# A change to a kernel

A Trainium2 kernel in Tile. Each change is traced through the code before it is run; then its result is given, and at the end why.

## The inputs

From the reference program:

~~~python
kernel_name = 'mk_conv_preact_d4_conv_nhwc128_e787d1'
~~~

The reference program's inputs, by name, type and shape:

~~~text
x: float32 [2, 128, 128, 128]
L0_conv_Wq: float32 [128, 128]
L0_conv_bq: float32 [128]
L0_conv_Wk: float32 [128, 128]
L0_conv_bk: float32 [128]
L0_conv_Wv: float32 [128, 128]
L0_conv_bv: float32 [128]
L0_conv_Wp: float32 [128, 128]
L0_conv_bp: float32 [128]
L0_conv_bias_table: float32 [2209, 4]
L1_conv_w1: float32 [128, 128, 16, 2]
L1_conv_w2: float32 [128, 128, 16, 2]
L1_conv_ff_w0: float32 [128, 512]
L1_conv_ff_b0: float32 [512]
L1_conv_ff_w1: float32 [512, 128]
L1_conv_ff_b1: float32 [128]
L1_conv_ln_g: float32 [128]
L1_conv_ln_b: float32 [128]
L2_conv_Wf: float32 [128, 128]
L2_conv_bf: float32 [128]
L2_conv_Wi: float32 [128, 128]
L2_conv_bi: float32 [128]
L2_conv_Wd: float32 [128, 128]
L2_conv_bd: float32 [128]
L2_conv_A_real: float32 [64, 7, 7]
L2_conv_A_imag: float32 [64, 7, 7]
L2_conv_B_real: float32 [64, 7, 7]
L2_conv_B_imag: float32 [64, 7, 7]
L3_conv_W_in: float32 [512, 128]
L3_conv_conv_w: float32 [256, 1, 3, 3]
L3_conv_conv_b: float32 [256]
L3_conv_x_proj_w: float32 [4, 40, 256]
L3_conv_dt_proj_w: float32 [4, 256, 8]
L3_conv_dt_proj_b: float32 [4, 256]
L3_conv_A_logs: float32 [1024, 16]
L3_conv_Ds: float32 [1024]
L3_conv_ln_w: float32 [256]
L3_conv_ln_b: float32 [256]
L3_conv_W_out: float32 [128, 256]
~~~

## The kernel

This version passes the check below. Parts that the changes do not touch are left out, as marked.

~~~python
import math
from contextlib import ExitStack, contextmanager
import numpy as np
import concourse.bass as bass
import concourse.tile as tile
from concourse import mybir
F32 = mybir.dt.float32
AF = mybir.ActivationFunctionType
ALU = mybir.AluOpType
PSUM = bass.MemoryType.PSUM
DRAM = bass.MemoryType.DRAM
P = 128
NB = 2
C = 128
HW = 128
NTOK = HW * HW
def cols_of(handle, n, offset=0):
    return bass.AP(handle.tensor, handle.offset + offset, [[1, P], [P, n // P]])
def rows_of(handle, n, offset=0):
    return bass.AP(handle.tensor, handle.offset + offset, [[0, P], [1, n]])
class Consts:
    def __init__(self, ctx, tc, ins):
        nc = tc.nc
        pool = ctx.enter_context(tc.tile_pool(name="consts", bufs=1))
        self.ident = pool.tile([P, P], F32, name="ident")
        nc.sync.dma_start(self.ident, ins["c_ident"])
# ... lines 27 to 32 left out
def rsqrt_of(nc, out, in_, eps, mhalf):
    nc.gpsimd.tensor_scalar(out, in_, eps, None, ALU.add)
    nc.gpsimd.tensor_tensor(out, out, mhalf, ALU.pow)
def group_affine(tc, cs, small, psum, stats, scale, shift, tag, ps_tag="gn_ps"):
# ... lines 37 to 46 left out
    nc.vector.scalar_tensor_tensor(var, dev, dev, mv[:, 1:2], ALU.mult, ALU.add)
# ... lines 48 to 52 left out
    nc.vector.tensor_scalar(shift, mean, scale, -1.0, ALU.mult, ALU.mult)
def halves_affine(tc, cs, small, psum, stats, scale, shift, tag):
    nc = tc.nc
    n = stats.shape[1] // 2
# ... lines 57 to 59 left out
    nc.vector.tensor_tensor(low, cs.group[:, 0:half], cs.group[:, half:P], ALU.add)
    nc.vector.tensor_scalar(low, low, 0.5, None, ALU.mult)
# ... lines 62 to 79 left out
    nc.vector.tensor_tensor(dev, dev, dev, ALU.mult)
    nc.vector.tensor_tensor(dev, dev, mv[:, :, 1], ALU.add)
# ... lines 82 to 84 left out
    nc.vector.tensor_scalar(shift, mean, scale, -1.0, ALU.mult, ALU.mult)
# ... lines 86 to 96 left out
        prev = last.get(i.engine)
        if prev is not None:
            tc.add_manual_dep(
                i, prev.name,
                mybir.DependencyInfo(mybir.DependencyClass.NoSync, mybir.DependencyReason.DATA),
                reason="in_order",
            )
        last[i.engine] = i
def layer0(tc, cs, ins, x, x1, stats1):
    nc = tc.nc
# ... lines 107 to 112 stand in the diff
        w = pool("l0_w", 1)
        one = pool("l0_one", 1)
        two = pool("l0_two", 2)
        three = pool("l0_three", 3)
        ps_s = pool("l0_ps_s", 1, space=PSUM)
        ps_t = pool("l0_ps_t", 2, space=PSUM)
        ps_o = pool("l0_ps_o", 1, space=PSUM)
        ps_m = pool("l0_ps_m", 1, space=PSUM)
        wt = {}
        for k in ("q", "k", "v", "p"):
            wt[k] = w.tile([P, P], F32, name=f"w{k}T")
            nc.sync.dma_start(wt[k], ins[f"w{k}T"])
        bcol = {}
# ... lines 126 to 146 stand in the diff
        nc.sync.dma_start(bprow, rows_of(ins["L0_conv_bp"], P))
        rowps = ps_m.tile([P, 512], F32, name="rowps", tag="misc")
        nc.tensor.matmul(rowps[:, 0:P], bvx, wt["p"], start=True, stop=True)
        rowb = w.tile([P, P], F32, name="rowb")
        nc.vector.tensor_tensor(rowb, rowps[:, 0:P], bprow, ALU.add)
# ... lines 152 to 158 stand in the diff
            xl = two.tile([P, 8, C], F32, name=f"xl_{b}_{blk}", tag="xl")
            nc.sync.dma_start(xl, x[b, blk * 8 : blk * 8 + 8].rearrange("r w c -> w r c"))
            stats[b, blk] = xl
        def stats_group(b, blk, g, ps, tag):
            xl = stats[b, blk]
            tps = ps.tile([P, 4, P], F32, name=f"xt_{b}_{blk}_{g}", tag=tag)
            for j in range(4):
                nc.tensor.transpose(tps[:, j, :], xl[:, 4 * g + j, :], cs.ident)
            nc.vector.bn_stats(stats[b][:, blk * 2 + g, :], tps.rearrange("p a b -> p (a b)"))
        def normalise(b):
            sc = one.tile([P, 1], F32, name=f"sc0_{b}", tag=f"sc0_{b}")
            sh = one.tile([P, 1], F32, name=f"sh0_{b}", tag=f"sh0_{b}")
            group_affine(tc, cs, two, ps_m, stats[b], sc, sh, f"l0_{b}", "misc")
            affine[b] = (sc, sh)
        def strip_load(b, k, half):
            r0 = 16 * k - 8 + 8 * half
            flip = r0 < 0 or r0 >= HW
            if flip:
                r0 = 1 if r0 < 0 else HW - 9
# ... lines 178 to 184 stand in the diff
            sc, sh = affine[b]
            tps = ps.tile([P, 4, P], F32, name=f"xq_{b}_{k}_{half}_{g}", tag=tag)
            for j in range(4):
# ... lines 188 to 211 stand in the diff
            for half in range(2):
                strip_load(b, k, half)
                for g in range(2):
                    strip_group(b, k, half, g, ps_t, "tps")
# ... lines 216 to 221 stand in the diff
            b, wh, ww = wins[m]
            r0, c0 = wh * WS, ww * WS
            v = held.setdefault(m, {})
            xres = two.tile([P, 2, C], F32, name=f"xres_{m}", tag="xres")
            for qt in range(2):
                nc.sync.dma_start(
                    xres[:, qt, :], x[b, r0 + 8 * qt : r0 + 8 * qt + 8, c0 : c0 + WS, :]
                )
            nc.gpsimd.tensor_tensor(
# ... lines 231 to 288 stand in the diff
        def biased(u, g, h):
            m, qt = divmod(u, 2)
            v = held[m]
            if g == 0 and h == 0:
                v["s", qt] = two.tile([P, NH, 1024], F32, name=f"s_{u}", tag="s")
# ... lines 294 to 302 stand in the diff
        def exponentials(u):
            m, qt = divmod(u, 2)
            v = held[m]
            s, nm = v["s", qt], v["nm", qt]
            nc.vector.tensor_tensor(nm[:, 2, :], nm[:, 0, :], nm[:, 1, :], ALU.min)
            for h in range(NH):
                nc.scalar.activation(
                    s[:, h, :], s[:, h, :], AF.Exp, bias=nm[:, 2, h : h + 1], scale=-1.0,
                    accum_out=v["sums"][:, qt, h : h + 1],
                )
        def turn(u, c):
# ... lines 314 to 316 left out
            if c == 0:
                v["pT", qt] = two.tile([P, NH, 8, P], F32, name=f"pT_{u}", tag="pT")
            tps = ps_t.tile([P, 4, P], F32, name=f"tps_{u}_{c}", tag="tps")
            for j in range(4):
                k0 = (4 * g + j) * P
                nc.tensor.transpose(tps[:, j, :], v["s", qt][:, h, k0 : k0 + P], cs.ident)
            dst = v["pT", qt][:, h, 4 * g : 4 * g + 4, :]
            if g == 0 and h < 3:
                nc.vector.tensor_copy(dst, tps)
            else:
                nc.scalar.copy(dst, tps)
        def outputs(u):
            m, qt = divmod(u, 2)
            v = held[m]
# ... lines 331 to 341 stand in the diff
            v = held[m]
            rec = two.tile([P, 2, NH], F32, name=f"rec_{m}", tag="rec")
            nc.vector.reciprocal(rec, v["sums"])
            recx = two.tile([P, 2, P], F32, name=f"recx_{m}", tag="recx")
            for qt in range(2):
                nc.gpsimd.tensor_copy(
                    recx[:, qt, :].rearrange("p (h d) -> p h d", d=HD),
                    rec[:, qt, :].unsqueeze(2).to_broadcast([P, NH, HD]),
                )
            v["recx"] = recx
        def spread(m):
# ... lines 353 to 361 stand in the diff
            v["rT"] = rT
        def weighted(m):
            v = held[m]
            aT = two.tile([P, 256], F32, name=f"aT_{m}", tag="aT")
            nc.vector.tensor_tensor(
                turned(aT), v["ops"].rearrange("p (a q) -> p a q", q=P),
                v["rT"].rearrange("p (a q) -> p a q", q=P), ALU.mult,
            )
            v["aT"] = aT
        def project(m):
            b, wh, ww = wins[m]
            r0, c0 = wh * WS, ww * WS
            v = held[m]
            pps = ps_m.tile([P, 512], F32, name=f"pps_{m}", tag="misc")
            for qt in range(2):
                nc.tensor.matmul(
                    pps[:, qt * P : (qt + 1) * P], v["aT"][:, qt * P : (qt + 1) * P], wt["p"],
# ... lines 379 to 381 left out
            nc.vector.tensor_tensor(
                xo, pps[:, 0:256].rearrange("p (a c) -> p a c", c=C), v["xres"], ALU.add
            )
            for qt in range(2):
                nc.sync.dma_start(
                    x1[b, r0 + 8 * qt : r0 + 8 * qt + 8, c0 : c0 + WS, :], xo[:, qt, :]
                )
            v["xo"] = xo
        def measure(m):
            b, wh, ww = wins[m]
            v = held.pop(m)
            xps = ps_m.tile([P, 512], F32, name=f"xps_{m}", tag="misc")
            for qt in range(2):
                nc.tensor.transpose(xps[:, qt * P : (qt + 1) * P], v["xo"][:, qt, :], cs.ident)
            nc.vector.bn_stats(stats1[b][:, wh * NW + ww, :], xps[:, 0:256])
        def background(u):
            m, qt = divmod(u, 2)
            b, wh, ww = wins[m]
            t = 2 * ww + qt
            k = wh + 2
            if k <= NW:
                if t in (0, 2):
                    strip_load(b, k, t // 2)
                if 1 <= t <= 4:
                    strip_group(b, k, (t - 1) // 2, (t - 1) % 2, ps_m, "misc")
# ... lines 407 to 410 left out
            if b + 1 < NB:
                if k <= NW:
                    if t == 11:
                        stats_load(b + 1, 2 * wh)
                    if t == 12:
                        stats_load(b + 1, 2 * wh + 1)
                    if 12 <= t:
                        j = t - 12
                        stats_group(b + 1, 2 * wh + j // 2, j % 2, ps_m, "misc")
                else:
# ... lines 421 to 423 left out
                        stats_load(b + 1, 15)
                    if 1 <= t <= 4:
                        stats_group(b + 1, 14 + (t - 1) // 2, (t - 1) % 2, ps_m, "misc")
                    if t == 6:
                        normalise(b + 1)
                    if t in (6, 8):
                        strip_load(b + 1, 0, (t - 6) // 2)
                    if 7 <= t <= 10:
                        strip_group(b + 1, 0, (t - 7) // 2, (t - 7) % 2, ps_m, "misc")
                    if t == 11:
# ... lines 434 to 439 stand in the diff
                stats_load(0, blk)
                for g in range(2):
                    stats_group(0, blk, g, ps_t, "tps")
# ... lines 443 to 453 stand in the diff
                ahead = 0 <= u + 1 < slots
                if qt == 1 and ahead and (m + 1) % (NW * NW) == 0 and m >= 0:
# ... lines 456 to 466 stand in the diff
                if first:
                    weighted(m - 1)
                if second:
                    reciprocals(m)
                if ahead:
                    scores(u + 1, 0)
                for i in range(4):
                    if ahead:
                        biased(u + 1, 0, i)
                    if live:
# ... lines 477 to 484 stand in the diff
                    scores(u + 1, 1)
                for i in range(4):
                    if ahead:
                        biased(u + 1, 1, i)
                    if live and i < 3:
                        turn(u, 5 + i)
                if qt == 0 and 0 <= m < len(wins):
# ... lines 492 to 507 stand in the diff
                    background(u)
def layer1(tc, cs, ins, x1, x2, stats1, stats2):
    nc = tc.nc
    NM, NCOMP, HID = 16, 32, 512
    with ExitStack() as ctx:
        pool = lambda name, bufs, **kw: ctx.enter_context(tc.tile_pool(name=name, bufs=bufs, **kw))
        w = pool("l1_w", 1)
        gtp = pool("l1_gt", 1)
        small = pool("l1_small", 2)
# ... lines 517 to 535 left out
        sc = w.tile([P, NB], F32, name="sc1")
        sh = w.tile([P, NB], F32, name="sh1")
        with tc.tile_pool(name="l1_gn_ps", bufs=1, space=PSUM) as gps:
            for b in range(NB):
                group_affine(tc, cs, small, gps, stats1[b], sc[:, b : b + 1], sh[:, b : b + 1], f"l1_{b}")
        sh0 = w.tile([P, NB], F32, name="sh1m0")
        nc.vector.tensor_scalar(sh0, sh, math.sqrt(HW), None, ALU.mult)
        for b in range(NB):
            gts = []
            with tc.tile_pool(name=f"l1_x_{b}", bufs=3) as xpool, \
                 tc.tile_pool(name=f"l1_f_{b}", bufs=2) as fpool, \
                 tc.tile_pool(name=f"l1_psa_{b}", bufs=2, space=PSUM) as psa:
                for d in range(2):
                    f = fpool.tile([P, 48, HW], F32, name=f"f_{b}_{d}", tag="f")
                    for blk in range(8):
                        n0 = blk * 16
                        xl = xpool.tile([P, 16, C], F32, name=f"xd_{b}_{d}_{blk}", tag="xd")
                        if d == 0:
                            nc.sync.dma_start(xl, x1[b, n0 : n0 + 16].rearrange("h w c -> w h c"))
                        else:
                            nc.sync.dma_start(xl, x1[b, :, n0 : n0 + 16, :])
                        for g in range(2):
# ... lines 558 to 562 left out
                            n1 = n0 + 8 * g
                            nc.scalar.activation(
                                f[:, :, n1 : n1 + 8].rearrange("c k n -> c n k"), fps,
                                AF.Copy, scale=sc[:, b : b + 1],
                            )
                    nc.vector.tensor_scalar(f[:, 0, :], f[:, 0, :], sh0[:, b : b + 1], None, ALU.add)
                    gm = fpool.tile([P, HW, NCOMP], F32, name=f"gm_{b}_{d}", tag="gm")
                    for k in range(NM):
                        wr, wi = wsp[d][:, :, k, 0], wsp[d][:, :, k, 1]
                        fr, fi, nfi = f[:, k, :], f[:, NM + k, :], f[:, 2 * NM + k, :]
                        mps = psa.tile([P, 2, HW], F32, name=f"mps_{b}_{d}_{k}", tag="mps")
# ... lines 574 to 581 left out
                    for g in range(8):
                        tps = psa.tile([P, 4, P], F32, name=f"gtp_{b}_{d}_{g}", tag="gtps")
                        for j in range(4):
                            n0 = 4 * (4 * g + j)
                            nc.tensor.transpose(
                                tps[:, j, :], gm[:, n0 : n0 + 4, :].rearrange("o n k -> o (n k)"), cs.ident
                            )
                        if g % 2:
                            nc.vector.tensor_copy(gt[:, 4 * g : 4 * g + 4, :], tps)
                        else:
                            nc.scalar.copy(gt[:, 4 * g : 4 * g + 4, :], tps)
                    gts.append(gt)
            with tc.tile_pool(name=f"l1_acc_{b}", bufs=1) as accp, \
                 tc.tile_pool(name=f"l1_m_{b}", bufs=2) as mp, \
                 tc.tile_pool(name=f"l1_psb_{b}", bufs=2, space=PSUM) as psb, \
                 tc.tile_pool(name=f"l1_psc_{b}", bufs=1, space=PSUM) as psc:
                acc = accp.tile([P, HW, HW], F32, name=f"acc_{b}")
                for d in (1, 0):
                    for g in range(32):
                        ips = psb.tile([P, 4, HW], F32, name=f"ips_{b}_{d}_{g}", tag="ips")
# ... lines 602 to 604 left out
                        if d == 1:
                            nc.scalar.copy(
                                acc[:, :, 4 * g : 4 * g + 4].rearrange("o h w -> o w h"), ips
                            )
                        else:
                            part = acc[:, 4 * g : 4 * g + 4, :]
                            nc.vector.tensor_tensor(part, part, ips, ALU.add)
                for tb in range(32):
# ... lines 613 to 616 left out
                    src = acc[:, 4 * tb : 4 * tb + 4, :].rearrange("o h w -> o (h w)")
                    for j in range(4):
                        hps = psb.tile([P, 512], F32, name=f"hps_{t}_{j}", tag="hps")
                        nc.tensor.matmul(hps, fw0[:, j * P : (j + 1) * P], src, start=True, stop=True)
                        nc.scalar.activation(h1[:, j, :], hps, AF.Relu, bias=fb0[:, j : j + 1])
                    ops = psb.tile([P, 4, C], F32, name=f"ops1_{t}", tag="ops1")
                    for r in range(4):
                        for j in range(4):
                            nc.tensor.matmul(
                                ops[:, r, :], h1[:, j, r * P : (r + 1) * P], fw1[:, j, :],
# ... lines 627 to 630 left out
                    nc.vector.tensor_tensor(h2, ops, wide(rows["ff_b1"]), ALU.add)
# ... lines 632 to 638 left out
                    for r in range(4):
                        nc.vector.tensor_scalar(
                            h2[:, r, :], h2[:, r, :], mv[:, r, 0:1], rstd[:, r : r + 1],
                            ALU.subtract, ALU.mult,
                        )
                    nc.gpsimd.tensor_tensor(xr, xr, wide(rows["ln_b"]), ALU.add)
                    nc.vector.tensor_tensor(h2, h2, wide(rows["ln_g"]), ALU.mult)
                    xo = mp.tile([P, 4, C], F32, name=f"xo1_{t}", tag="xo1")
                    nc.vector.tensor_tensor(xo, h2, xr, ALU.add)
                    xps = psc.tile([P, 4, P], F32, name=f"xps1_{t}", tag="xps1")
                    for r in range(4):
                        nc.tensor.transpose(xps[:, r, :], xo[:, r, :], cs.ident)
# ... lines 651 to 653 left out
                    nc.scalar.copy(xT, xps)
                    nc.sync.dma_start(x2[b, :, 512 * tb : 512 * tb + 512], xT)
def layer2(tc, cs, ins, x2, x3, stats2, stats3):
    nc = tc.nc
    HC = C // 2
    N = 512
    STEPS = HW * HW // (2 * N)
    with ExitStack() as ctx:
        pool = lambda name, bufs, **kw: ctx.enter_context(tc.tile_pool(name=name, bufs=bufs, **kw))
        w = pool("l2_w", 1)
        one = pool("l2_one", 1)
        two = pool("l2_two", 2)
        three = pool("l2_three", 3)
        wcat = w.tile([P, 3, C], F32, name="wcat")
        bcol = w.tile([P, 3, 2], F32, name="bcol")
        for j, k in enumerate("fid"):
            nc.scalar.dma_start(wcat[:, j, :], ins[f"L2_conv_W{k}"])
            h = ins[f"L2_conv_b{k}"]
            for p0 in (0, HC):
                nc.scalar.dma_start(
                    bcol[p0 : p0 + HC, j, :], bass.AP(h.tensor, h.offset, [[1, HC], [HC, 2]])
# ... lines 675 to 680 left out
        nc.vector.tensor_scalar(minus, cs.ident, -1.0, None, ALU.mult)
        ker = w.tile([P, 2, 2, HC], F32, name="ker")
        nc.gpsimd.memset(ker, 0.0)
        for j, k in enumerate("AB"):
# ... lines 685 to 690 left out
            nc.vector.tensor_scalar(ker[64:113, j, 1, :], ker[64:113, j, 1, :], -1.0, None, ALU.mult)
        aff = w.tile([P, 2, NB, 2], F32, name="aff")
        wg = w.tile([P, NB, 3, C], F32, name="wg")
        bias = w.tile([P, NB, 3, 2], F32, name="bias")
        with tc.tile_pool(name="l2_gn_ps", bufs=1, space=PSUM) as gps:
            for b in range(NB):
# ... lines 697 to 700 left out
                for r in range(2):
                    cols = slice(r * HC, (r + 1) * HC)
                    for p0 in (0, HC):
                        nc.tensor.matmul(
                            aps[p0 : p0 + HC, r, :], cs.ident[:, cols], st, start=True, stop=True
                        )
                        for j in range(3):
                            nc.tensor.matmul(
                                bps[p0 : p0 + HC, j, r : r + 1], wcat[:, j, cols], st[:, 1:2],
# ... lines 710 to 712 left out
                nc.vector.tensor_tensor(bias[:, b], bcol, bps, ALU.add)
                nc.vector.tensor_scalar(bias[:, b, 0], bias[:, b, 0], 2.0, None, ALU.add)
                nc.vector.tensor_scalar(wg[:, b], wcat, st[:, 0:1], None, ALU.mult)
# ... lines 716 to 718 left out
        halves = ((0, 0), (HC, 1))
        held = {}
# ... lines 721 to 727 left out
        def tile_of(i, name, shape, pl=one, tag=None):
            held.setdefault(i, {})[name] = t = pl.tile(shape, F32, name=f"{name}_{i}", tag=tag or f"l2{name}")
            return t
        D, W, H = [P, 2, NB, N], [P, NB, N], [P, N]
        def load(i):
            xT = tile_of(i, "xT", [P, NB, 2 * N], two)
            p0 = 2 * N * i
            for b in range(NB):
                nc.sync.dma_start(xT[:, b, :], x2[b, :, p0 : p0 + 2 * N])
            tab = tile_of(i, "tab", [P, 2 * N])
            nc.sync.dma_start(tab, ins["c_fft"][:, p0 : p0 + 2 * N])
        def load_halves(i):
            xh = tile_of(i, "xh", D, three)
            for q, h in halves:
                p0 = 2 * N * i + N * h
                for r in range(2):
                    nc.sync.dma_start(
                        xh[q : q + HC, r],
                        x2[:, r * HC : (r + 1) * HC, p0 : p0 + N].rearrange("b c n -> c b n"),
                    )
        def store(i):
            xh = held[i]["xh"]
            for q, h in halves:
                p0 = 2 * N * i + N * h
                for r in range(2):
                    nc.sync.dma_start(
                        x3[:, r * HC : (r + 1) * HC, p0 : p0 + N].rearrange("b c n -> c b n"),
                        xh[q : q + HC, r],
                    )
        def kernels(i, j, name):
            ps = tile_of(i, name, [P, 2, N], ps_a, "l2aps")
            for r in range(2):
                for q, h in halves:
                    nc.tensor.matmul(
                        ps[q : q + HC, r, :], ker[:, j, r, :], held[i]["tab"][:, h * N : (h + 1) * N],
# ... lines 763 to 765 left out
        def gate(i, j, r):
            ps = tile_of(i, f"g{j}{r}", W, ps_g, "l2gps")
            for b in range(NB):
                for q, h in halves:
# ... lines 770 to 773 left out
        def gated(i, j, r, out, func):
            for b in range(NB):
                A.activation(out[:, r, b], held[i][f"g{j}{r}"][:, b], func, bias=bias[:, b, j, r : r + 1])
        def front(i):
# ... lines 778 to 781 left out
            def a2():
                V.tensor_tensor(tile_of(i, "mag", H), h("sq")[:, 0], h("sq")[:, 1], ALU.add)
            def a3():
                A.activation(h("mag"), h("mag"), AF.Sqrt, bias=eps_col)
            def a4():
                V.tensor_scalar(tile_of(i, "rec", H), h("mag"), 1e-8, None, ALU.add)
# ... lines 788 to 791 left out
            def a7():
                V.scalar_tensor_tensor(h("rec"), h("mag"), 0.95, h("rec"), ALU.mult, ALU.mult)
            def a8():
                V.tensor_tensor(tile_of(i, "ar", [P, 2, N], two), h("aps"), over(h("rec"), 2), ALU.mult)
            def a9():
                A.activation(tile_of(i, "sq", [P, 2, N]), h("ar"), AF.Square)
            def a10():
                V.tensor_tensor(tile_of(i, "al", H, two), h("sq")[:, 0], h("sq")[:, 1], ALU.add)
                kernels(i, 1, "bps")
            def a11():
                A.copy(tile_of(i, "br", [P, 2, N]), h("bps"))
# ... lines 803 to 822 left out
            def d4(r):
                if r == 0:
                    tile_of(i, "up", D)
                A.activation(h("up")[:, r], h("e")[:, r], AF.Identity, bias=one_col)
# ... lines 827 to 830 left out
            def c5():
                V.scalar_tensor_tensor(h("e"), h("up"), -1.0, h("e"), ALU.add, ALU.subtract)
            def d6(r):
                ps = tile_of(i, f"sp{r}", W, ps_s, "l2sps")
                for b in range(NB):
                    nc.tensor.matmul(ps[:, b], cs.ident, h("s")[:, r, b], start=True, stop=False)
                    nc.tensor.matmul(ps[:, b], cs.ident, h("ln")[:, r, b], start=False, stop=False)
                    nc.tensor.matmul(ps[:, b], minus, h("e")[:, r, b], start=False, stop=True)
            def d7(r):
                V.scalar_tensor_tensor(h("ig")[:, r], h(f"sp{r}"), 0.1, h("ig")[:, r], ALU.mult, ALU.mult)
            def n1(r):
                if r == 0:
                    tile_of(i, "xn", D, tag="l2up")
                for b in range(NB):
                    A.activation(
                        h("xn")[:, r, b], h("xh")[:, r, b], AF.Identity,
                        scale=aff[:, r, b, 0:1], bias=aff[:, r, b, 1:2],
                    )
            def v1():
                V.tensor_tensor(tile_of(i, "v", D, two), h("xn"), both(h("br")[:, 0]), ALU.mult)
            def v2():
                V.tensor_tensor(h("xn"), h("xn"), both(h("br")[:, 1]), ALU.mult)
            def v3():
                V.tensor_tensor(h("v")[:, 0], h("v")[:, 0], h("xn")[:, 1], ALU.subtract)
            def v4():
                V.tensor_tensor(h("v")[:, 1], h("v")[:, 1], h("xn")[:, 0], ALU.add)
            def v5():
                V.tensor_tensor(h("v"), h("v"), h("ig"), ALU.mult)
            g = lambda j, r: (lambda: gate(i, j, r))
            k = lambda f, r: (lambda: f(r))
            return [
# ... lines 862 to 864 left out
                a8, g(0, 1), a9, k(n1, 0), k(f1, 1), a10, a11, k(n1, 1), v1, v2, v3, v4, v5,
            ]
        def back(i):
# ... lines 868 to 875 left out
            M, AD, SU = ALU.mult, ALU.add, ALU.subtract
            def last(r):
                ps = tile_of(i, f"xs{r}", W, ps_s, "l2sps")
                for n in range(NB):
                    nc.tensor.matmul(ps[:, n], cs.ident, v["xh"][:, r, n], start=True, stop=False)
                    nc.tensor.matmul(ps[:, n], cs.ident, v["hv"][:, r, n], start=False, stop=False)
                    nc.tensor.matmul(ps[:, n], cs.ident, v["m1"][:, r, n], start=False, stop=True)
                A.copy(v["xh"][:, r], ps)
# ... lines 884 to 948 left out
def layer3_conv(tc, cs, ins, x3, xs, xst, sc, sh):
# ... lines 950 to 952 left out
    with ExitStack() as ctx:
        pool = lambda name, bufs, **kw: ctx.enter_context(tc.tile_pool(name=name, bufs=bufs, **kw))
        w = pool("l3a_w", 1)
        two = pool("l3a_two", 2)
        three = pool("l3a_three", 3)
# ... lines 958 to 968 left out
        nc.vector.tensor_tensor(
            cw, cw, win.unsqueeze(1).to_broadcast([P, most, 256]), ALU.mult
        )
        for b in range(NB):
            for hg in range(4):
# ... lines 974 to 981 left out
                end = min(32 * hg + 33, HW)
                while r < end:
                    n = min(8, end - r)
                    xl = two.tile([P, 8, HW], F32, name=f"x3l_{b}_{hg}_{r}", tag="x3l")
                    nc.sync.dma_start(
                        xl[:, 0:n, :].rearrange("c r w -> c (r w)"), x3[b, :, r * HW : (r + n) * HW]
                    )
                    p0 = r - 32 * hg + 1
                    nc.scalar.activation(
                        xpad[:, p0 : p0 + n, 1:129], xl[:, 0:n, :], AF.Identity,
                        bias=sh[:, b : b + 1], scale=sc[:, b : b + 1],
                    )
                    r += n
                xw = []
                for e in range(2):
                    t = f"{b}_{hg}_{e}"
                    ep = slice(e * P, (e + 1) * P)
                    xz = three.tile([P, 34, 130], F32, name=f"xz_{t}", tag="xz")
                    nc.gpsimd.memset(xz[:, :, 0:1], 0.0)
                    nc.gpsimd.memset(xz[:, :, 129:130], 0.0)
                    for r in range(0, 34, 4):
                        n = min(4, 34 - r)
                        zps = ps_z.tile([P, 4, HW], F32, name=f"zps_{t}_{r}", tag="zps")
# ... lines 1005 to 1008 left out
                        nc.scalar.copy(xz[:, r : r + n, 1:129], zps[:, 0:n, :])
                    xwe = three.tile([P, 4, 32, 32], F32, name=f"xw_{t}", tag="xw")
                    xw.append(xwe)
                    for g in range(4):
                        cps = ps_c.tile([P, 8, HW], F32, name=f"cps_{t}_{g}", tag="cps")
# ... lines 1014 to 1035 left out
                for wg in range(4):
# ... lines 1037 to 1047 left out
                    for g in range(4):
                        tps = ps_t.tile([P, 2, 2, P], F32, name=f"xtps_{t}_{g}", tag="x3t")
# ... lines 1050 to 1061 left out
def layer3_scan(tc, cs, ins, xs, xst, yc, ys):
    nc = tc.nc
    NS, DR, NX, T = 16, 8, 40, 512
    with ExitStack() as ctx:
        pool = lambda name, bufs, **kw: ctx.enter_context(tc.tile_pool(name=name, bufs=bufs, **kw))
        w = pool("l3b_w", 1)
        one = pool("l3b_one", 1)
        two = pool("l3b_two", 2)
        three = pool("l3b_three", 3)
# ... lines 1071 to 1074 left out
        ps_m = pool("l3b_ps_m", 3, space=PSUM)
# ... lines 1076 to 1110 left out
        held = {}
# ... lines 1112 to 1122 left out
        def load_u(i):
# ... lines 1124 to 1127 left out
            if k % 2:
                cols = px.rearrange("(h t w) d -> w h t d", h=32, w=4)
# ... lines 1130 to 1171 left out
                ps = ps_m.tile([P, T], F32, name=f"dtps_{tag_of(i)}_{e}", tag="misc")
# ... lines 1173 to 1214 left out
        def spread(i):
# ... lines 1216 to 1220 left out
            for n in range(4):
                src = bass.AP(dd.tensor, dd.offset, [[T, 32], [32 * T, 8], [1, T]])
# ... lines 1223 to 1225 left out
            for n in range(4):
                src = bass.AP(cd.tensor, cd.offset + n * T, [[0, 32], [4 * T, 4], [1, T]])
                nc.sync.dma_start(cb[32 * n : 32 * n + 32], src)
            v["db"], v["cb"] = db, cb
        def turn(g):
            def f(i):
                v = held[i]
                tps = ps_m.tile([P, 2, 2, P], F32, name=f"dltps_{tag_of(i)}_{g}", tag="misc")
                for j in range(2):
                    for e in range(2):
                        p0 = (2 * g + j) * P
# ... lines 1237 to 1276 left out
        def unturn(g):
            def f(i):
# ... lines 1279 to 1284 left out
                tps = ps_m.tile([P, 2, 2, P], F32, name=f"ytps_{tag_of(i)}_{g}", tag="misc")
                for j in range(2):
                    for e in range(2):
                        p0 = (2 * g + j) * P
# ... lines 1289 to 1351 left out
        def sums(g):
# ... lines 1353 to 1355 left out
            if q == 0:
                v.setdefault("yps", {})[e] = ps_y.tile(
# ... lines 1358 to 1365 left out
        def tiles(g):
# ... lines 1367 to 1374 left out
            c0 = 8 * q + 4 * e
# ... lines 1376 to 1404 left out
        slots = 8 * len(parts)
# ... lines 1406 to 1425 left out
def layer3_out(tc, cs, ins, x3, ys, out, sc, sh):
    nc = tc.nc
    D = 256
    T = 4 * HW
    with ExitStack() as ctx:
        pool = lambda name, bufs, **kw: ctx.enter_context(tc.tile_pool(name=name, bufs=bufs, **kw))
        w = pool("l3c_w", 1)
        two = pool("l3c_two", 2)
# ... lines 1434 to 1443 left out
        held = {}
# ... lines 1445 to 1491 left out
        def weigh(m):
            v = held[m]
            yT = two.tile([P, 2, T], F32, name=f"yT_{m}", tag="yT")
            for e in range(2):
# ... lines 1496 to 1500 left out
                nc.scalar.activation(
                    yT[:, e, :], yps.rearrange("c r w -> c (r w)"), AF.Identity,
                    bias=lnb[:, e : e + 1], scale=lnw[:, e : e + 1],
# ... lines 1504 to 1506 left out
        def project(m):
            v = held.pop(m)
            b, it = divmod(m, 32)
            ops = ps.tile([P, 4, C], F32, name=f"ops3_{m}", tag="ops3")
# ... lines 1511 to 1526 left out
def program(tc, ins, out):
    nc = tc.nc
    with ExitStack() as ctx:
        dram = ctx.enter_context(tc.tile_pool(name="scratch", bufs=1, space=DRAM))
        cs = Consts(ctx, tc, ins)
        keep = ctx.enter_context(tc.tile_pool(name="keep", bufs=1))
# ... lines 1533 to 1545 left out
        sc = keep.tile([P, NB], F32, name="sc3")
        sh = keep.tile([P, NB], F32, name="sh3")
# ... lines 1548 to 1561 left out
    two = np.where(k == 0, 1.0, 2.0)
# ... lines 1563 to 1587 left out
def laid_out(inputs):
# ... lines 1589 to 1592 left out
    tab = g("L0_conv_bias_table")
# ... lines 1594 to 1624 left out
~~~

## The check

Each version is built for the chip and then run in the instruction-level simulator with its race detector on. The run must end, and the outputs must be finite and agree with the reference within bounds. A version can fail by a data race, a semaphore race, a deadlock, NaN or inf, wrong values, a read of memory that it has not written, or a refusal by the build. The simulator fills memory that was never written with NaN and refuses most reads of bytes that still belong to an earlier tile. Tile gives a tile its slot at its first write; tiles of one tag take their slots in the order in which the code first writes them, while other ready work may be reordered; a deadlock over slots is found when the kernel is built.

## Change 1, to the kernel above

~~~diff
--- before.py
+++ after.py
@@ -107,6 +107,7 @@
     NH, HD, WS, HS = 4, 32, 16, 8
     HP = HW + 2 * HS
     NW = HW // WS
+    NC = HP // WS
     qscale = HD ** -0.5
     with ExitStack() as ctx:
         pool = lambda name, bufs, **kw: ctx.enter_context(tc.tile_pool(name=name, bufs=bufs, **kw))
@@ -126,21 +127,19 @@
         for k in ("q", "k", "v"):
             bcol[k] = w.tile([P, 1], F32, name=f"b{k}col")
             nc.sync.dma_start(bcol[k], cols_of(ins[f"L0_conv_b{k}"], P))
-        bias = w.tile([P, 2, NH, 1024], F32, name="relbias")
+        BR = 36
+        bias = w.tile([P, NH, 2, BR, WS], F32, name="relbias")
         tab = ins["table_rev"]
-        for qt in range(2):
-            for h in range(NH):
-                for r in range(4):
-                    ry = HS + 4 * qt + r
+        for h in range(NH):
+            for r in range(4):
+                for a in range(2):
                     src = bass.AP(
                         tab.tensor,
-                        tab.offset + h * tab.shape[1] + 736 - 31 - 47 * ry,
-                        [[1, 32], [47, 32], [1, 32]],
+                        tab.offset + h * tab.shape[1] + 736 - 31 - 47 * (HS + 4 + r) + WS * a,
+                        [[1, 32], [47, BR], [1, WS]],
                     )
                     p0 = 96 - 32 * r
-                    nc.scalar.dma_start(
-                        bias[p0 : p0 + 32, qt, h, :].rearrange("p (a b) -> p a b", b=32), src
-                    )
+                    nc.scalar.dma_start(bias[p0 : p0 + 32, h, a], src)
         bvx = w.tile([P, P], F32, name="bvx")
         nc.vector.tensor_copy(bvx, bcol["v"].to_broadcast([P, P]))
         bprow = w.tile([P, P], F32, name="bprow")
@@ -152,7 +151,7 @@
         def turned(a):
             return a.rearrange("p (a q) -> p a q", q=P)[:, :, ::-1]
         stats, affine = {}, {}
-        xs_, kc = {}, {}
+        xs_, kc, vs = {}, {}, {}
         def stats_load(b, blk):
             if blk == 0:
                 stats[b] = one.tile([P, 32, 6], F32, name=f"st0_{b}", tag=f"st0_{b}")
@@ -178,7 +177,7 @@
             xl = two.tile([P, 8, C], F32, name=f"xs_{b}_{k}_{half}", tag="xl")
             nc.sync.dma_start(xl, x[b, r0 : r0 + 8].rearrange("r w c -> w r c"))
             if half == 0:
-                xs_[b, k] = three.tile([P, WS, HP], F32, name=f"xp_{b}_{k}", tag="xp")
+                xs_[b, k] = three.tile([P, NC, WS, WS], F32, name=f"xp_{b}_{k}", tag="xp")
             xs_[b, k, half] = (xl, flip)
         def strip_group(b, k, half, g, ps, tag):
             xl, flip = xs_[b, k, half]
@@ -188,24 +187,27 @@
                 r = 4 * g + j
                 nc.tensor.transpose(tps[:, j, :], xl[:, 7 - r if flip else r, :], cs.ident)
             r = 8 * half + 4 * g
-            nc.vector.tensor_scalar(
-                xs_[b, k][:, r : r + 4, HS : HS + HW], tps, sc, sh, ALU.mult, ALU.add
-            )
+            for n in range(2):
+                src = tps.rearrange("p r (c n w) -> p c r n w", n=2, w=HS)[:, :, :, n]
+                dst = xs_[b, k][:, n : n + NW, r : r + 4, HS * (1 - n) : HS * (2 - n)]
+                nc.vector.tensor_scalar(dst, src, sc, sh, ALU.mult, ALU.add)
         def strip_sides(b, k):
             xp = xs_[b, k]
-            nc.gpsimd.tensor_copy(xp[:, :, 0:HS], xp[:, :, 2 * HS : HS : -1])
-            nc.gpsimd.tensor_copy(xp[:, :, HS + HW : HP], xp[:, :, HP - 10 : HP - 18 : -1])
+            nc.gpsimd.tensor_copy(xp[:, 0, :, 1:HS], xp[:, 0, :, WS - 1 : HS : -1])
+            nc.gpsimd.tensor_copy(xp[:, 0, :, 0:1], xp[:, 1, :, 0:1])
+            nc.gpsimd.tensor_copy(xp[:, NW, :, HS : WS - 1], xp[:, NW, :, HS - 2 :: -1])
+            nc.gpsimd.tensor_copy(xp[:, NW, :, WS - 1 : WS], xp[:, NW - 1, :, WS - 1 : WS])
         def keys(b, k, j):
             if j == 0:
-                kc[b, k] = three.tile([P, WS, HP], F32, name=f"kc_{b}_{k}", tag="kc")
+                kc[b, k] = three.tile([P, NC, WS, WS], F32, name=f"kc_{b}_{k}", tag="kc")
             cols = slice(384 * j, 384 * j + 384)
             kps = ps_m.tile([P, 512], F32, name=f"kps_{b}_{k}_{j}", tag="misc")
             nc.tensor.matmul(
-                kps[:, 0:384], wt["k"], xs_[b, k].rearrange("p a b -> p (a b)")[:, cols],
+                kps[:, 0:384], wt["k"], xs_[b, k].rearrange("p a r c -> p (a r c)")[:, cols],
                 start=True, stop=True,
             )
             nc.vector.tensor_scalar(
-                kc[b, k].rearrange("p a b -> p (a b)")[:, cols], kps[:, 0:384],
+                kc[b, k].rearrange("p a r c -> p (a r c)")[:, cols], kps[:, 0:384],
                 bcol["k"], None, ALU.add,
             )
         def strip_now(b, k):
@@ -216,6 +218,20 @@
             strip_sides(b, k)
             for j in range(6):
                 keys(b, k, j)
+        def values(b, k, j):
+            if j == 0:
+                vs[b, k] = three.tile([P, 2 * NC, P], F32, name=f"v_{b}_{k}", tag="v")
+            n0, n1 = 4 * j, min(4 * j + 4, 2 * NC)
+            xp = xs_[b, k].rearrange("p a r c -> p (a r c)")
+            vps = ps_m.tile([P, 512], F32, name=f"vps_{b}_{k}_{j}", tag="misc")
+            for n in range(n0, n1):
+                nc.tensor.matmul(
+                    vps[:, (n - n0) * P : (n - n0 + 1) * P], xp[:, n * P : (n + 1) * P], wt["v"],
+                    start=True, stop=True,
+                )
+            (nc.scalar.copy if j % 2 else nc.vector.tensor_copy)(
+                vs[b, k][:, n0:n1, :].rearrange("p n c -> p (n c)"), vps[:, 0 : (n1 - n0) * P]
+            )
         wins = [(b, wh, ww) for b in range(NB) for wh in range(NW) for ww in range(NW)]
         held = {}
         def residual(m):
@@ -231,58 +247,36 @@
                 xres, xres, rowb.unsqueeze(1).to_broadcast([P, 2, C]), ALU.add
             )
             v["xres"] = xres
-        def pixels(m):
-            b, wh, ww = wins[m]
-            c0 = ww * WS
-            v = held.setdefault(m, {})
-            xw = one.tile([P, 2, 512], F32, name=f"xw_{m}", tag="xw")
-            for g in range(2):
-                nc.gpsimd.tensor_copy(
-                    xw[:, g].rearrange("p (a b) -> p a b", b=32), xs_[b, wh + g][:, :, c0 : c0 + 32]
-                )
-            v["xw"] = xw
         def queries(m):
             b, wh, ww = wins[m]
-            c0 = ww * WS
             v = held.setdefault(m, {})
             qps = ps_m.tile([P, 512], F32, name=f"qps_{m}", tag="misc")
+            halves = qps[:, 0:256].rearrange("p (g r n c) -> p g n r c", g=2, r=HS, n=2)
             for g in range(2):
-                nc.tensor.matmul(
-                    qps[:, P * g : P * g + P], wt["q"],
-                    xs_[b, wh + g][:, 8 - 8 * g : 16 - 8 * g, c0 + HS : c0 + HS + WS],
-                    start=True, stop=True,
-                )
+                for n in range(2):
+                    nc.tensor.matmul(
+                        halves[:, g, n], wt["q"],
+                        xs_[b, wh + g][
+                            :, ww + n, 8 - 8 * g : 16 - 8 * g, HS * (1 - n) : HS * (2 - n)
+                        ],
+                        start=True, stop=True,
+                    )
             qT = two.tile([P, 256], F32, name=f"qT_{m}", tag="qT")
             nc.vector.tensor_scalar(
                 turned(qT), qps[:, 0:256].rearrange("p (a q) -> p a q", q=P),
                 bcol["q"], qscale, ALU.add, ALU.mult,
             )
             v["qT"] = qT
-        def values(m, g):
-            v = held[m]
-            if g == 0:
-                v["v"] = two.tile([P, 8, P], F32, name=f"v_{m}", tag="v")
-            vps = ps_m.tile([P, 512], F32, name=f"vps_{m}_{g}", tag="misc")
-            for j in range(4):
-                nc.tensor.matmul(
-                    vps[:, j * P : (j + 1) * P], v["xw"][:, g, j * P : (j + 1) * P], wt["v"],
-                    start=True, stop=True,
-                )
-            if g == 0:
-                nc.scalar.copy(v["v"][:, 0:4, :], vps)
-            else:
-                nc.vector.tensor_copy(v["v"][:, 4:8, :], vps)
         def scores(u, g):
             m, qt = divmod(u, 2)
             b, wh, ww = wins[m]
-            c0 = ww * WS
             v = held[m]
             v["sps", qt, g] = []
             for h in range(NH):
                 hp = slice(HD * h, HD * h + HD)
                 sps = ps_s.tile([P, 512], F32, name=f"sps_{u}_{g}_{h}", tag=f"sps{h}")
                 nc.tensor.matmul(
-                    sps, v["qT"][hp, qt * P : (qt + 1) * P], kc[b, wh + g][hp, :, c0 : c0 + 32],
+                    sps, v["qT"][hp, qt * P : (qt + 1) * P], kc[b, wh + g][hp, ww : ww + 2].rearrange("p a r c -> p (a r c)"),
                     start=True, stop=True,
                 )
                 v["sps", qt, g].append(sps)
@@ -294,9 +288,11 @@
                 v["nm", qt] = two.tile([P, 3, NH], F32, name=f"nm_{u}", tag="nm")
                 if qt == 0:
                     v["sums"] = two.tile([P, 2, NH], F32, name=f"sums_{m}", tag="sums")
-            cols = slice(512 * g, 512 * g + 512)
+            blocks = lambda a: a.rearrange("p (a n) -> p a n", a=2)
+            r0 = 4 * (1 - qt) + WS * g
             nc.vector.tensor_tensor_reduce(
-                v["s", qt][:, h, cols], v["sps", qt, g][h], bias[:, qt, h, cols],
+                blocks(v["s", qt][:, h, 512 * g : 512 * g + 512]), blocks(v["sps", qt, g][h]),
+                bias[:, h, :, r0 : r0 + WS, :].rearrange("p a r c -> p a (r c)"),
                 op0=ALU.add, op1=ALU.min, scale=-1.0, scalar=3.0e38,
                 accum_out=v["nm", qt][:, g, h : h + 1],
             )
@@ -331,11 +327,13 @@
             if qt == 0:
                 v["ops"] = ps_o.tile([P, 256], F32, name=f"ops_{m}", tag="ops")
             pT = v["pT", qt]
+            b, wh, ww = wins[m]
             for j in range(8):
+                vb = vs[b, wh + j // 4][:, 2 * ww + j % 4]
                 for h in range(NH):
                     hp = slice(HD * h, HD * h + HD)
                     nc.tensor.matmul(
-                        v["ops"][hp, qt * P : (qt + 1) * P], v["v"][:, j, hp], pT[:, h, j, :],
+                        v["ops"][hp, qt * P : (qt + 1) * P], vb[:, hp], pT[:, h, j, :],
                         start=(j == 0), stop=(j == 7),
                     )
         def reciprocals(m):
@@ -353,9 +351,8 @@
             v = held[m]
             rps = ps_m.tile([P, 512], F32, name=f"rps_{m}", tag="misc")
             for qt in range(2):
-                nc.tensor.matmul(
-                    rps[:, qt * P : (qt + 1) * P], v["recx"][:, qt, :], cs.ident,
-                    start=True, stop=True,
+                nc.tensor.transpose(
+                    rps[:, qt * P : (qt + 1) * P], v["recx"][:, qt, :], cs.ident
                 )
             rT = two.tile([P, 256], F32, name=f"rT_{m}", tag="rT")
             nc.scalar.copy(rT, rps[:, 0:256])
@@ -434,6 +431,13 @@
                         strip_sides(b + 1, 0)
                     if 12 <= t <= 14:
                         keys(b + 1, 0, t - 12)
+        def row_values(m):
+            b, wh, ww = wins[m]
+            k = wh + 2
+            if k <= NW and ww >= 3:
+                values(b, k, ww - 3)
+            if k > NW and b + 1 < NB and ww >= 6:
+                values(b + 1, 0, ww - 6)
         slots = 2 * len(wins)
         with in_order(tc):
             for blk in range(16):
@@ -443,11 +447,11 @@
             normalise(0)
             strip_now(0, 0)
             strip_now(0, 1)
+            for k in range(2):
+                for j in range(5):
+                    values(0, k, j)
             residual(0)
-            pixels(0)
             queries(0)
-            values(0, 0)
-            values(0, 1)
             for u in range(-1, slots + 3):
                 m, qt = divmod(u, 2)
                 live = 0 <= u < slots
@@ -456,11 +460,10 @@
                     b = wins[m + 1][0]
                     for j in (3, 4, 5):
                         keys(b, 0, j)
+                    for j in (2, 3, 4):
+                        values(b, 0, j)
                     strip_now(b, 1)
-                    pixels(m + 1)
                     queries(m + 1)
-                    values(m + 1, 0)
-                    values(m + 1, 1)
                 edge = lambda n: n < len(wins) and n % (NW * NW) != 0
                 first = qt == 0 and 1 <= m <= len(wins)
                 second = qt == 1 and 0 <= m < len(wins)
@@ -477,8 +480,8 @@
                         turn(u, i)
                 if first:
                     project(m - 1)
-                if second and edge(m + 1):
-                    values(m + 1, 0)
+                if second:
+                    row_values(m)
                 if live:
                     turn(u, 4)
                 if ahead:
@@ -492,16 +495,16 @@
                     if m + 1 < len(wins):
                         residual(m + 1)
                     if edge(m + 1):
-                        pixels(m + 1)
                         queries(m + 1)
                 if second:
                     spread(m)
                 if ahead:
                     exponentials(u + 1)
-                if second and edge(m + 1):
-                    values(m + 1, 1)
                 if live:
                     outputs(u)
+                if second and m + 1 < len(wins) and not edge(m + 1):
+                    for j in range(5):
+                        values(wins[m + 1][0], 1, j)
                 if first:
                     measure(m - 1)
                 if live:
~~~

### Trace

1. The hunks in order.
   - `NC = HP // WS`: 144 // 16 = 9.
   - `relbias` becomes [P, 4, 2, 36, 16], with new DMA sources.
   - `vs` dict is added.
   - The `xp` and `kc` tiles become [P, 9, 16, 16].
   - `strip_group` writes in two halves; `strip_sides` uses four copies; `keys` has new rearranges.
   - `values(b, k, j)` works per strip, with tag "v" in `three` at [P, 18, 128] and PSUM tag "misc".
   - `pixels` and the window `values` are removed; `queries` uses four matmuls into `qps`.
   - `scores` and `biased` get new column orders; `outputs` reads `vs`; `spread` uses a transpose.
   - `row_values` and new calls are added in the prologue, at the image boundary and after `outputs`.

2. Bias table. The old element was 705 - 47*(8+4qt+r) + x + 47a + b. The new one is 705 - 47*(12+r) + 16a + x + 47R + c, read at R = `4 * (1 - qt) + WS * g` + row.
   - For qt=1, R starts at 0 and ry is 12+r, as before. For qt=0, R starts at 4, and -47*12 + 47*4 = -47*8.
   - Largest R is 4+16+15 = 35, inside BR = 36.
   - Lowest source index is at r=3: 705-705 = 0. Highest is 141+16+31+1645+15 = 1848; the old highest was 329+31+1457+31 = 1848. All reads stay in the range used before. The four `p0` blocks cover 128 partitions.

3. `strip_group`. Image column x = 16c+8n+w lies at padded column x+8.
   - n=0 gives chunk c, inner 8+w; the code writes `[0:8]`, inner 8:16.
   - n=1 gives padded column 16(c+1)+w, so chunk c+1, inner w; the code writes `[1:9]`, inner 0:8.
   - Source and destination are both [P, 8, 4, 8], three free dims. Vector reads PSUM fp32 and writes SBUF, which is legal.
   - Left for the sides: chunk 0 inner 0:8 and chunk 8 inner 8:16.

4. `strip_sides`. The old left side was column i = column 16-i, for i from 0 to 7.
   - Chunk 0 inner 1:8 takes 15..9, seven elements each. Inner 0 takes chunk 1 inner 0, padded column 16.
   - The old right side was 136..143 from 134..127. Chunk 8 inner 8:15 takes `HS - 2 :: -1` = 6..0, seven elements, which are columns 134..128. Inner 15 takes chunk 7 inner 15, column 127.
   - Could the open-ended negative slice misparse? `turned` already uses `::-1`, whose end is likewise open.
   - Can the Pool cores race? Every copy stays in its own partitions, and none reads what another of the four writes. All sides are filled.

5. Key order. `kc[b, wh + g][hp, ww : ww + 2]` is 2*256 = 512 contiguous columns in order (a, r, c). `biased` splits scores into two blocks of 256. The bias slice has a-stride 576 and merges (r c), because a row of 16 follows the next without a gap. Shapes are [P, 2, 256] three times. Is the two-free-dim form of the reduce legal? The three-pattern tensor layout in the Trainium skill's page on DVE scalar operands is 3-D, but it has no immediates and this call passes two, so it does not settle this. The accumulated min is a stabilizer shared by all exponentials; it goes to one [P,1] as before. How the builder reduces over two free dims is not printed, and a single output per partition leaves no other natural reading. A small doubt stays.

6. Value order. `turn` block j of 128 columns in group g covers a = j//2 and rows 8*(j%2) onward. `values` block n covers strip columns 128n, so n = 2a + row half. `outputs` reads `vs[b, wh + j // 4][:, 2 * ww + j % 4]`, the same block. For ww=7 and j=7 the index is 17, the last of 18. In `values`, j=4 handles n 16..17, and `(n1 - n0) * P` = 256. Each PSUM block is a complete single matmul, so a later start flag cannot damage a partial sum: per the Trainium skill's PSUM page it clears bits, not data.

7. `queries`. `halves[:, g, n]` is [P, 8, 8] at offset 128g+8n, row step 16. The moving operand takes chunk ww+n, rows 8-8g to 16-8g, and inner 8:16 for n=0 or 0:8 for n=1. Window columns 0..7 are padded 16ww+8.., and columns 8..15 are chunk ww+1 inner 0..7. The four writes fill all 256 columns in pixel order. This one is correct.

8. Are values written before they are read? The prologue does strips 0 and 1 for image 0. In row wh, `row_values` with ww 3..7 gives j 0..4 of strip wh+2, and its first reader is row wh+1.
   - The first call falls at t=7. Strip groups end at t=4. The lines calling `strip_sides` and `keys` here are left out; the visible sibling schedule puts sides one step after the last group (groups 7..10, sides 11), which suggests t=5.
   - Last case: wh=6 has k=8, done at ww=7.
   - Boundary, m=63: j=0 of `vs[1, 0]` came at m=62 (t=13, sides at 11). At u=127 j=2,3,4 come first, then `row_values(63)` does j=1. So all five are written before `outputs(128)`. Strip 1 is written after `outputs(127)`, by the `values(wins[m + 1][0], 1, j)` calls. For image 1, wh=7 skips because b+1 = 2.

9. Slots of "v", three of them. During row wh, strips wh and wh+1 are read, and wh+2 takes the slot of wh-1, last read by the previous row's `outputs`. In row 7, (1,0) takes the slot of (0,6). (1,1) needs the slot of (0,7), last read in `outputs(127)`; its first write is coded after that call, so the ordered engines have no cycle. Had it stood before, it would wait on later PE work; it does not.

10. Slots of `xp`. (1,1) takes the slot of (0,7), whose readers `queries(63)` and its keys and values are earlier. (1,2) follows in u=128, taking (0,8). Row 1's strip 3 replaces strip 0, whose values are long done. "misc" has one buffer, and every new `vps` is evacuated before the next misc tile, so program order is a workable order. The removed `xw` and window "v" have no reader left.

11. `spread`. The old matmul with `recx` stationary and the identity moving gives recx transposed; the transpose gives the same full fp32 tile, into the same 256 columns.

12. Space. "v" grows from 8192 to 27648 bytes, `xw` drops 4096, and bias drops 32768-18432 = 14336. Net is +1024 bytes per partition. A rough sum of the layer's printed tiles is near 190 KiB against about 208 KiB, so the growth should fit.

13. Weighing. No fault has been found. The riskiest new access is the boundary allocation of `vs[1, 1]`, closed by the `values(wins[m + 1][0], 1, j)` call standing after `outputs(u)`. Remaining doubts are the left-out sides line and the two-free-dim reduce. The forecast is that the version passes.

Verdict before the run: it passes the check (chance of passing: 87 in 100).

### Result

The version passed the check. It also gave the right result on a Trainium2 chip.

## Why change 1 passed

A near version deadlocked:

~~~text
DeadlockException: Deadlock detected!
Tile vps_1_1_1_18098 (needed by I-18099, InstMatmult from kernel.py::230) is waiting for a slot of tag 'misc' of pool 'l0_ps_m' (bufs=1); all of that tag's slots are held by vps_1_1_0_18092.
Tile v_1_1_18091 (needed by I-18097, InstTensorCopy from kernel.py::234) is waiting for a slot of tag 'v' of pool 'l0_three' (bufs=3); all of that tag's slots are held by v_0_7_12576, v_0_8_14769, v_1_0_17789.
If the tiles on a line above must be live at the same time, raise bufs= for their tag or give some of them another tag.
  line 1620, in kernel: with tile.TileContext(nc) as tc:
~~~

From that version to this one:

~~~diff
--- before.py
+++ after.py
@@ -219,6 +219,4 @@
             for j in range(6):
                 keys(b, k, j)
-            for j in range(5):
-                values(b, k, j)
         def values(b, k, j):
             if j == 0:
@@ -450,4 +448,7 @@
             strip_now(0, 0)
             strip_now(0, 1)
+            for k in range(2):
+                for j in range(5):
+                    values(0, k, j)
             residual(0)
             queries(0)
@@ -502,4 +503,7 @@
                 if live:
                     outputs(u)
+                if second and m + 1 < len(wins) and not edge(m + 1):
+                    for j in range(5):
+                        values(wins[m + 1][0], 1, j)
                 if first:
                     measure(m - 1)
~~~

The risky place is the image boundary. Tag `v` has three buffers, and `outputs(127)` reads both `vs[0, 7]` and `vs[0, 8]` through `vs[b, wh + j // 4]`. `vs[1, 0]` is already being filled, so `vs[1, 1]` needs the slot of `vs[0, 7]`.

In this version its first write comes from `values(wins[m + 1][0], 1, j)`, placed after `outputs(u)`. The last readers of the old tile stand earlier in the order kept by `in_order(tc)`, and the slot can be freed.

The near version called `values(b, k, j)` inside `strip_now`. At the boundary `strip_now(b, 1)` stands before `outputs(127)`. The message shows the cycle: `v_1_1_18091` waits while `v_0_7_12576`, `v_0_8_14769` and `v_1_0_17789` hold the slots. Its first write, I-18097, is also the evacuation of `vps_1_1_0_18092`, which holds the only `misc` slot, so matmul I-18099 cannot start. The matmuls of `outputs(127)`, likely the readers that keep `v_0_7_12576` alive, stand behind that matmul on the tensor engine.

The deciding rule comes from the check's slot statement, the code's order and the message: a slot taken at first write must not depend on readers that stand behind work waiting for that write. The block layouts of `keys`, `values`, `queries` and the bias also agree, and the run confirms them.

The trace in hindsight. The forecast was right. Step 9 decided it: it named the slot of (0,7), its last read in `outputs(127)`, and the wait that an earlier call would cause, which is the near version's deadlock.

Step 10 is false in "(1,2) follows in u=128, taking (0,8)". At u=128 only `strip_load` calls tile(); the first write, in `strip_group` at t=1, is at u=129. The conclusion is unaffected.

The index ranges 0 and 1848, the last block 17 and the net 1024 bytes recount correctly.

Step 8 guessed the left-out `strip_sides` line, and step 5 left the reduce over two free dims open. The pass, in simulator and on the chip, shows that the sides are filled in time and that the reduce is right for this kernel; it does not show that the sides stand at t=5.

To carry over. When per-window tiles become per-strip tiles shared by neighbouring rows, list the live tiles of the tag at the row and image boundaries, and check that each new tile's first write stands after the last reader of the slot it takes, or at least that this reader does not stand behind work waiting for that write, where program order is kept per engine.
